# Software-pipelined layer-norm and projection phase across the Vector, Scalar, Tensor and Sync engines, with value-table stores moved to the Scalar queue

A Trainium2 kernel in raw Bass, reviewed for correctness before it was run.

## The reference

~~~python
import numpy as np
import jax
import jax.numpy as jnp
def _softmax(x, axis=-1):
    return jax.nn.softmax(x, axis=axis)
def _gelu(x):
    return jax.nn.gelu(x, approximate=True)
def _silu(x):
    return jax.nn.silu(x)
def _sigmoid(x):
    return jax.nn.sigmoid(x)
def _layernorm(x, axis=-1, eps=1e-05):
    m = jnp.mean(x, axis=axis, keepdims=True)
    v = jnp.var(x, axis=axis, keepdims=True)
    return (x - m) / jnp.sqrt(v + eps)
def _scatter_add(tgt, idx, src, axis=0):
    return tgt.at[idx].add(src)
def _segment_sum(src, seg, n):
    return jax.ops.segment_sum(src, seg, n)
kernel_name = 'mk_adj_preln_d2_adj_r2_c1e627'
def setup_inputs(seed: int=0):
    np.random.seed(seed)
    _w = jnp.asarray
    def _rec_inputs():
        import jax
        import jax.numpy as jnp
        _gk = jax.random.key(seed)
        x = -0.000929 + 1 * jax.random.normal(jax.random.fold_in(_gk, 1), (8192, 128), jnp.float32)
        _w = (1.0 + jnp.arange(8192, dtype=jnp.float32)) ** (-0.5)
        _w = _w / _w.mean()
        _pij = jnp.clip(0.000244141 * _w[:, None] * _w[None, :], 0.0, 1.0)
        _a = jax.random.uniform(jax.random.fold_in(_gk, 2), (8192, 8192)) < _pij
        adj = _a.astype(jnp.int32)
        return (x, adj)
    x, adj = _rec_inputs()
    def _L0_gnn_setup():
        import jax, jax.numpy as jnp
        import numpy as np
        NEG_INF = -1000000000.0
        key = jax.random.key(seed)
        k1, k2, k3, k4 = jax.random.split(key, 4)
        N, Fin, Fout = (4096, 128, 128)
        h = jax.random.normal(k1, (N, Fin), dtype=jnp.float32)
        adj = jax.random.randint(k2, (N, N), 0, 2, dtype=jnp.int32)
        W = jax.random.normal(k3, (Fin, Fout), dtype=jnp.float32) * (1.0 / np.sqrt(Fin))
        a = jax.random.normal(k4, (2 * Fout,), dtype=jnp.float32) * (1.0 / np.sqrt(2 * Fout))
        return {'h': h, 'adj': adj, 'W': W, 'a': a}
    _L0_gnn_all = _L0_gnn_setup()
    _L0_gnn_in = {k: v for k, v in _L0_gnn_all.items() if k in ('W', 'a')}
    del _L0_gnn_all
    def _L1_gnn_setup():
        import jax, jax.numpy as jnp
        import numpy as np
        N = 4096
        D_IN = 128
        D_OUT = 128
        ALPHA = 0.2
        NEG = -9000000000000000.0
        key = jax.random.key(seed)
        k1, k2, k3, k4 = jax.random.split(key, 4)
        input = jax.random.normal(k1, (N, D_IN), dtype=jnp.float32)
        adj = jax.random.randint(k2, (N, N), 0, 2, dtype=jnp.int32)
        lim_w = 1.414 * np.sqrt(6.0 / (D_IN + D_OUT))
        W = jax.random.uniform(k3, (D_IN, D_OUT), jnp.float32, -lim_w, lim_w)
        lim_a = 1.414 * np.sqrt(6.0 / (2 * D_OUT + 1))
        a = jax.random.uniform(k4, (2 * D_OUT, 1), jnp.float32, -lim_a, lim_a)
        return {'input': input, 'adj': adj, 'W': W, 'a': a}
    _L1_gnn_all = _L1_gnn_setup()
    _L1_gnn_in = {k: v for k, v in _L1_gnn_all.items() if k in ('W', 'a')}
    del _L1_gnn_all
    return {'x': x, 'adj': adj, 'L0_gnn_W': _L0_gnn_in['W'], 'L0_gnn_a': _L0_gnn_in['a'], 'L1_gnn_W': _L1_gnn_in['W'], 'L1_gnn_a': _L1_gnn_in['a']}
def reference(x, adj, L0_gnn_W, L0_gnn_a, L1_gnn_W, L1_gnn_a):
    import jax
    import jax.numpy as jnp
    def _L0_gnn_ref(h, adj, W, a):
        import jax, jax.numpy as jnp
        import numpy as np
        NEG_INF = -1000000000.0
        Fout = W.shape[1]
        Wh = h @ W
        a1, a2 = (a[:Fout], a[Fout:])
        s_key = Wh @ a1
        s_qry = Wh @ a2
        e = jax.nn.leaky_relu(s_qry[:, None] + s_key[None, :], negative_slope=0.2)
        scores = jnp.where(adj > 0, e, jnp.float32(NEG_INF))
        attention = jax.nn.softmax(scores, axis=1)
        h_prime = attention @ Wh
        return jax.nn.elu(h_prime)
    def _L1_gnn_ref(input, adj, W, a):
        import jax, jax.numpy as jnp
        import numpy as np
        N = 4096
        D_IN = 128
        D_OUT = 128
        ALPHA = 0.2
        NEG = -9000000000000000.0
        h = input @ W
        a1 = a[:D_OUT, 0]
        a2 = a[D_OUT:, 0]
        e = (h @ a1)[:, None] + (h @ a2)[None, :]
        e = jnp.where(e > 0, e, ALPHA * e)
        e = jnp.where(adj > 0, e, NEG)
        attention = jax.nn.softmax(e, axis=1)
        h_prime = attention @ h
        return jax.nn.elu(h_prime)
    h = jnp.maximum(_layernorm(x, axis=-1), 0.0)
    x = x + _L0_gnn_ref(h, adj, L0_gnn_W, L0_gnn_a)
    h = jnp.maximum(_layernorm(x, axis=-1), 0.0)
    x = x + _L1_gnn_ref(h, adj, L1_gnn_W, L1_gnn_a)
    return x
_drawn_inputs = setup_inputs
def setup_inputs(seed=0):
    import zlib
    import numpy as np
    out = dict(_drawn_inputs(seed))
    spreads = {}
    factors = {}
    for name, (base, spread) in spreads.items():
        noise = np.random.default_rng([zlib.crc32(name.encode()), seed]).standard_normal(out[name].shape)
        drawn = base * np.exp(spread * noise) if base else spread * noise
        out[name] = jnp.asarray(drawn.astype(out[name].dtype))
    for name, factor in factors.items():
        out[name] = (out[name] * factor).astype(out[name].dtype)
    return out
~~~

## The kernel before

This version passed the check below.

Parts that the change does not touch are left out, as marked.

~~~python
from contextlib import ExitStack
import numpy as np
import concourse.bass as bass
from concourse import mybir
from concourse.alu_op_type import AluOpType as ALU
ACT = mybir.ActivationFunctionType
AX = mybir.AxisListType
F32 = mybir.dt.float32
BF16 = mybir.dt.bfloat16
I32 = mybir.dt.int32
U16 = mybir.dt.uint16
P = 128
WORD = 16
NW = P // WORD
FIND = 8
DEAL = 6
OPENING = ((1, 16), (2, 8), (3, 5), (2, 8), (4, 3), (4, 3))
Q, SLIM = 4, 2
CELLS = 16
RING = 4
CH = 4
EPS = 1e-5
ALPHA = 0.2
MASKED = -1e30
FLOOR = -1e28
BLOCK_CODE = 1 << WORD
CONSTANTS = 7
class Chain:
    def __init__(self, eng, sem):
        self.eng, self.sem, self.n = eng, sem, 0
    def done(self, ins):
        ins.then_inc(self.sem, 1)
        self.n += 1
    def wait(self):
        self.eng.wait_ge(self.sem, self.n)
    def link(self, ins):
        self.done(ins)
        self.wait()
    def restart(self):
        if self.n:
            self.wait()
            self.eng.sem_clear(self.sem)
            self.n = 0
def gat_two_layers(nc, x, adj, W0, a0, W1, a1, ident_c, code_c, bitmask_c, block_c, lane_c, iota_c, before_c, out):
    N, F = x.shape
    T = N // P
    T2 = T // 2
    NC2 = T // CH // 2
    LD = 4
    LW = N // LD
    LB = LW // P
    VW = F + 3
    QC, KC, ONE = F, F + 1, F + 2
    VS = VW + 1
    opening = [o for k, o in enumerate(OPENING) if sum(n for n, _ in OPENING[:k + 1]) <= T]
    first_alike = sum(n for n, _ in opening)
    NO = len(opening)
    NP = NO + (T - first_alike) // Q
    SL = max(-(-T // g) * g for g in [SLIM, DEAL] + [g for _, g in opening])
    PW = NW + 1
    NG = -(-T // SLIM)
    table = nc.dram_tensor("value_table", [N, VS], F32, kind="Internal").ap()
    x1 = nc.dram_tensor("x_between_layers", [N, F], F32, kind="Internal").ap()
    layer_in, layer_out = [x, x1], [x1, out]
    with ExitStack() as ctx:
        def sb(name, shape, dt=F32):
            return ctx.enter_context(nc.sbuf_tensor(name, shape, dt))
        def sem(name):
            return ctx.enter_context(nc.semaphore(name))
        def sem2(name):
            return [sem(f"{name}{i}") for i in range(2)]
        ident = sb("ident", [P, P])
        ones = sb("ones", [P, P])
        code_f = sb("code_f", [P, NW])
        code = sb("code", [P, NW], BF16)
        bitmask = sb("bitmask", [P, P], U16)
        blockcode = sb("blockcode", [P, T])
        lane = sb("lane", [P, 1])
        iota = sb("iota", [P, P])
        lanes_before = sb("lanes_before", [P, P])
        Wx = [sb(f"Wx{l}", [P, F + 2]) for l in range(2)]
        acol = [sb(f"acol{l}", [P, 2]) for l in range(2)]
        WT = sb("WT", [P, P])
        xin = sb("xin", [P, 2, CH, F])
        stat = sb("stat", [P, 4, CH])
        hrow = sb("hrow", [P, 2, CH, F])
        vrow = sb("vrow", [P, 2, CH, VS])
        vsum = sb("vsum", [P, CH, VS])
        qcol = sb("qcol", [P, T])
        sumrep = sb("sumrep", [P, VS])
        gathered = sb("gathered", [P, max(RING * CELLS * VS, LD * LW)])
        rows = gathered[:, 0:RING * CELLS * VS].rearrange("p (r c w) -> p r c w", r=RING, c=CELLS)
        adj_in = gathered[:, 0:LD * LW].bitcast(I32).rearrange("p (k n) -> p k n", k=LD)
        occ = sb("occ", [P, T])
        occ01 = sb("occ01", [P, T])
        base = sb("base", [P, T])
        cnt = sb("cnt", [P, 2])
        top = sb("top", [P, NW, FIND])
        topi = sb("topi", [P, NW, FIND], I32)
        rank = sb("rank", [P, 1])
# ... lines 101 to 111 left out
        words = sb("words", [P, T, SL, NW], U16)
        idx = sb("idx", [P, T, SL], U16)
        nfind = sb("nfind", [1, T], I32)
        nslots = sb("nslots", [1, T], I32)
        npair = sb("npair", [1, NP], I32)
        ngather = sb("ngather", [1, NG, NP], I32)
        load = sb("load", [1, T], I32)
        idxs = sb("idxs", [P, RING, CELLS], I32)
        bits = sb("bits", [P, CELLS * P], U16)
        sc = sb("sc", [P, 2, CELLS * P])
        pr = sb("pr", [P, 2, CELLS * P])
        scratch = sc[:, :, :].rearrange("p b c -> p (b c)")
        lane_dist = scratch[:, 0:FIND * P].rearrange("p (s i) -> p s i", s=FIND)
        at_lane = scratch[:, FIND * P:2 * FIND * P].rearrange("p (s i) -> p s i", s=FIND)
        codes = scratch[:, 2 * FIND * P:2 * FIND * P + 2 * NW * T].rearrange("p (b w c) -> p b w c", b=2, w=NW)
        cen = scratch[:, 3 * FIND * P:3 * FIND * P + CH * F].rearrange("p (q f) -> p q f", q=CH)
        gsum = scratch[0:1, 3 * FIND * P:]
        a01 = pr[:, :, :].rearrange("p b c -> p (b c)")[:, 0:N // 2].bitcast(BF16).rearrange("p (k n) -> p k n", k=LD)
        hT = pr[:, :, 0:CH * P]
        kr = sb("kr", [P, 2, Q, P])
        qb = sb("qb", [P, 2, Q, P])
        mb = sb("mb", [P, 2, Q, P])
        found = sb("found", [P, 2, Q])
        m_run = sb("m_run", [P, 2, Q])
        m_new = sb("m_new", [P, 2, Q])
        m_fall = sb("m_fall", [P, 2, Q])
        corr = sb("corr", [P, 2, Q])
        acc = sb("acc", [P, 2, Q, VW])
        empty = sb("empty", [P, 2, Q])
        den = sb("den", [P, 2, Q])
        num = sb("num", [P, 2, Q, F])
# ... lines 143 to 145 left out
        ps = ctx.enter_context(nc.psum_tensor("ps", [P, 8, 512], F32))
        kT = [ps[:, b, :].rearrange("p (t i) -> p t i", t=Q) for b in range(2)]
        mrep = kT
        qrep = [ps[:, 2 + b, :].rearrange("p (t i) -> p t i", t=Q) for b in range(2)]
        prod = [ps[:, 4 + 2 * b:6 + 2 * b, :].rearrange("p k (t w) -> p (k t) w", t=Q // 2)[:, :, 0:VW] for b in range(2)]
        s_const, s_memset, s_W, s_init = sem("s_const"), sem("s_memset"), sem("s_W"), sem("s_init")
        s_wt, s_wts, s_wa, s_was = sem("s_wt"), sem("s_wts"), sem("s_wa"), sem("s_was")
        s_var, s_std = sem2("s_var"), sem2("s_std")
        s_xin, s_h, s_hT, s_hTs = sem2("s_xin"), sem2("s_h"), sem2("s_hT"), sem2("s_hTs")
        s_wh, s_vrow, s_q, s_vs, s_tab = sem2("s_wh"), sem2("s_vrow"), sem2("s_q"), sem2("s_vs"), sem2("s_tab")
        s_sum, s_sumrep = sem("s_sum"), sem("s_sumrep")
        s_adj = [sem(f"s_adj{i}") for i in range(LD)]
        s_conv = [sem(f"s_conv{i}") for i in range(LD)]
        s_pack = [sem(f"s_pack{i}") for i in range(LD)]
        s_code, s_cnt, s_cntT = sem2("s_code"), sem2("s_cnt"), sem2("s_cntT")
        s_relu, s_place, s_dist, s_lane, s_items, s_dealt = sem("s_relu"), sem("s_place"), sem("s_dist"), sem("s_lane"), sem("s_items"), sem("s_dealt")
        s_slots, s_packed = sem("s_slots"), sem("s_packed")
# ... lines 163 to 177 left out
        def each_set(eng, body):
            p = 0
            while p < NP:
                rounds = (NP - 2 - p) // RING if p > NO else 0
                if rounds < 1:
                    body(p, Tiles(p), p % RING, p % 2)
                    p += 1
                    continue
                with eng.Fori(0, rounds) as j:
                    for i in range(p, p + RING):
                        body(j * RING + i, Tiles(j * RING + i), i % RING, i % 2)
# ... lines 189 to 191 left out
        def registers(eng, name, start):
# ... lines 193 to 195 left out
            return regs
        def chunk(dram, c):
            return dram[bass.ds(c * (CH * P), CH * P), :].rearrange("(q p) f -> p q f", p=P)
        def credit(eng, *sems):
            for s in sems:
                eng.sem_inc(s, 1)
        def hold(eng, s, value):
            eng.wait_ge(s, value)
            eng.sem_inc(s_held, 1)
        block = ctx.enter_context(nc.Block())
        @block.sync
        def _(sp):
            for dst, src in ((ident, ident_c), (code_f, code_c), (bitmask, bitmask_c), (blockcode, block_c),
                             (lane, lane_c), (iota, iota_c), (lanes_before, before_c)):
                sp.dma_start(dst[:, :], src).then_inc(s_const, 16)
            for l, (W, a) in enumerate(((W0, a0), (W1, a1))):
                sp.dma_start(Wx[l][:, 0:F], W).then_inc(s_W, 16)
                with nc.allow_non_contiguous_dma(reason="256 numbers"):
                    sp.dma_start(acol[l][:, :], a.rearrange("(s p) -> p s", p=P)).then_inc(s_W, 16)
            def load_x(layer):
                with sp.Fori(0, NC2) as cc:
                    for b in range(2):
                        sp.wait_ge(s_h[b], layer * NC2 + cc + 1)
                        sp.dma_start(xin[:, b], chunk(layer_in[layer], 2 * cc + b)).then_inc(s_xin[b], 16)
                        if b == 1:
                            store_values(layer, cc)
            def store_values(layer, cc):
                for b in range(2):
                    sp.wait_ge(s_vrow[b], layer * NC2 + cc + 2)
                    sp.dma_start(chunk(table, 2 * cc + b), vrow[:, b]).then_inc(s_tab[b], 16)
            def load_adj():
                with sp.Fori(0, T2) as tt:
                    for b in range(2):
                        t = 2 * tt + b
                        for k in range(LD):
                            sp.wait_ge(s_conv[k], t + 1)
                            sp.dma_start(adj_in[:, k], adj[bass.ds(t * P, P), k * LW:(k + 1) * LW]).then_inc(s_adj[k], 16)
            def rows_of(dram, S):
                return dram[bass.ds(S.first * P, S.n * P), :].rearrange("(t i) f -> i t f", t=S.n)
            def residual_and_store(layer):
                def store(p, b):
                    sp.wait_ge(s_fin, layer * NP + p + 3)
                    S = Tiles(p)
                    sp.dma_start(rows_of(layer_out[layer], S), obuf[:, b, 0:S.n]).then_inc(s_out[b], 16)
                def body(p, S, r, b):
                    sp.wait_ge(s_fin, layer * NP + p + 1)
                    sp.dma_start(xres[:, b, 0:S.n], rows_of(layer_in[layer], S)).then_inc(s_xres[b], 16)
                    if isinstance(p, int) and p == 0:
                        return
                    store(p - 1, 1 - b)
                each_set(sp, body)
                store(NP - 1, 1)
                for b in range(2):
                    sp.wait_ge(s_out[b], 16 * (NP // 2) * (layer + 1))
            load_x(0)
            load_adj()
# ... lines 252 to 255 left out
        def _(pool):
            chain = Chain(pool, s_gchain)
            unit = registers(pool, "pool_unit", 1)
            def sum_values(layer):
                chain.link(pool.memset(vsum[:, :, :], 0.0))
                chain.restart()
                with pool.Fori(0, NC2) as cc:
                    for b in range(2):
                        pool.wait_ge(s_vrow[b], layer * NC2 + cc + 2)
                        ins = pool.tensor_tensor(vsum[:, :, 0:VW], vsum[:, :, 0:VW], vrow[:, b, :, 0:VW], ALU.add)
                        chain.link(ins)
                        pool.sem_inc(s_vs[b], 1)
                    chain.restart()
            def gather(layer):
                for b in range(2):
                    pool.wait_ge(s_tab[b], 16 * NC2 * (layer + 1))
                def gather_group(S, r, g):
                    u = pool.snap(unit[r])
                    hold(pool, s_pv[r], u)
                    c = S.n * S.G
                    pool.tensor_copy(idxs[:, r, 0:c].rearrange("p (t s) -> p t s", t=S.n),
                                     idx[:, bass.ds(S.first, S.n), bass.ds(g * S.G, S.G)]).then_inc(s_idx[r], 1)
                    n = [pool.value_load(nslots[0:1, bass.ds(S.first + i, 1)], min_val=1, max_val=T) for i in range(S.n)]
                    hold(pool, s_idx[r], u)
                    for i in range(S.n):
                        for s in range(S.G):
                            at = i * S.G + s
                            with pool.If(n[i] > g * S.G + s):
                                pool.indirect_dma_start(
                                    out=rows[:, r, at, :], out_offset=None, in_=table[:, :],
                                    in_offset=bass.IndirectOffsetOnAxis(ap=idxs[:, r, at:at + 1], axis=0),
                                ).then_inc(s_rows[r], 16)
                    pool.reg_add(unit[r], unit[r], 1)
                def body(p, S, r, b):
                    if isinstance(p, int) and p < RING:
                        pool.wait_ge(s_packed, p + 1)
                    n = pool.value_load(npair[0:1, bass.ds(p, 1)], min_val=1, max_val=T)
                    with pool.Fori(0, (n + S.G - 1) // S.G) as g:
                        gather_group(S, r, g)
                each_set(pool, body)
            credit(pool, *s_vs)
            pool.memset(words[:, :, :, :], 2 ** WORD - 1).then_inc(s_slots, 1)
            pool.memset(idx[:, :, :], 0).then_inc(s_slots, 1)
            pool.wait_ge(s_init, 1)
            sum_values(0)
            pool.wait_ge(s_packed, 1)
            gather(0)
            sum_values(1)
            gather(1)
        @block.scalar
        def _(act):
            unit = registers(act, "act_unit", 1)
            landed = registers(act, "act_landed", 0)
            def project(layer):
                with act.Fori(0, NC2) as cc:
                    c = layer * NC2 + cc
                    for b in range(2):
                        act.wait_ge(s_var[b], c + 1)
                        act.activation(stat[:, 2, :], stat[:, 2, :], ACT.Sqrt).then_inc(s_std[b], 1)
                        act.wait_ge(s_hT[b], c + 2)
                        act.activation(hT[:, b, :], ps[:, b, :], ACT.Copy).then_inc(s_hTs[b], 1)
                        with act.If(c > 0):
                            hold(act, s_tab[b], 16 * c)
                        act.wait_ge(s_wh[b], c + 1)
                        act.wait_ge(s_vs[b], c + 1)
                        act.wait_ge(s_q[b], c + 1)
                        wh = ps[:, 2 + 2 * b:4 + 2 * b, :].rearrange("p k (h w) -> p (k h) w", h=2)
                        act.activation(vrow[:, b, :, 0:F + 2], wh[:, :, 0:F + 2], ACT.Copy).then_inc(s_vrow[b], 1)
                        act.wait_ge(s_vrow[b], c + 2)
                        act.activation(qcol[:, bass.ds((2 * cc + b) * CH, CH)], vrow[:, b, :, QC], ACT.Copy).then_inc(s_q[b], 1)
            def attend(layer):
                def score(p, S, r, b, g):
                    more = act.value_load(ngather[0:1, bass.ds(g, 1), bass.ds(p, 1)], min_val=0, max_val=16 * S.n * S.G)
                    act.reg_add(landed[r], landed[r], more)
                    act.wait_ge(s_rows[r], act.snap(landed[r]))
                    for i in range(S.n):
                        for s in range(S.G):
                            ins = act.activation(S.cells(sc[:, b])[:, i, s, :], qrep[b][:, i, :], ACT.Identity,
                                                 bias=rows[:, r, i * S.G + s, KC:KC + 1])
                    ins.then_inc(s_zq[r], 1)
                def spread_query(S, b):
                    act.activation(qb[:, b, 0:S.n], qcol[:, bass.ds(S.first, S.n)][:, :, None].to_broadcast([P, S.n, P]),
                                   ACT.Copy).then_inc(s_qb, 1)
                def exponential(S, r, b):
                    act.activation(pr[:, b, 0:S.n * S.G * P], sc[:, b, 0:S.n * S.G * P], ACT.Exp).then_inc(s_p[r], 1)
                def exponentials(S, r, b):
                    u = act.snap(unit[r])
                    act.wait_ge(s_d[r], u)
                    exponential(S, r, b)
                    act.sem_inc(s_corr[r], 1)
                    act.reg_add(unit[r], unit[r], 1)
                def later_groups(p, S, r, b, n):
                    with act.Fori(1, (n + S.G - 1) // S.G) as g:
                        score(p, S, r, b, g)
                        u = act.snap(unit[r])
# ... lines 351 to 392 left out
            def pack():
                turn = act.alloc_register("act_turn")
                act.reg_mov(turn, 1)
                def lanes():
                    u = act.snap(turn)
                    act.wait_ge(s_place, u)
                    for s in range(FIND):
                        ins = act.activation(lane_dist[:, s, :], iota[:, :], ACT.Abs, bias=less_lane[:, s:s + 1])
                    ins.then_inc(s_dist, 1)
                    act.wait_ge(s_dist, u)
                    act.activation(at_lane[:, :, :], lane_dist[:, :, :], ACT.Relu, bias=1.0, scale=-1.0).then_inc(s_lane, 1)
                    act.reg_add(turn, turn, 1)
                def convert(t):
# ... lines 406 to 408 left out
                    act.wait_ge(s_relu, t + 1)
                    act.activation(a01[:, 1, :], a01[:, 1, :], ACT.Sign).then_inc(s_conv[1], 1)
                def further_lanes(t):
                    if T > FIND:
# ... lines 413 to 418 left out
                lanes()
                with act.Fori(2, T) as t:
                    convert(t)
                    further_lanes(t - 2)
# ... lines 423 to 425 left out
                further_lanes(T - 1)
            credit(act, *s_hTs, *s_vrow, *s_q)
            project(0)
            pack()
# ... lines 430 to 434 left out
        def _(dve):
            chain = Chain(dve, s_vchain)
            unit = registers(dve, "dve_unit", 1)
            def init():
                dve.memset(ones[:, :], 1.0).then_inc(s_memset, 1)
                chain.done(dve.memset(vrow[:, :, :, VW - 1:VS], 1.0))
                chain.done(dve.memset(acc[:, :, :, :], 0.0))
                dve.wait_ge(s_const, 16 * CONSTANTS)
                chain.link(dve.tensor_copy(code[:, :], code_f[:, :]))
                dve.sem_inc(s_init, 1)
                for l in range(2):
                    dve.wait_ge(s_wt, l + 1)
                    dve.tensor_copy(WT[:, :], ps[:, 0, 0:P]).then_inc(s_wts, 1)
                    dve.wait_ge(s_wa, l + 1)
                    qh = 1 - l
                    dve.tensor_copy(Wx[l][:, F:F + 1], ps[:, 1, qh:qh + 1]).then_inc(s_was, 1)
                    dve.tensor_copy(Wx[l][:, F + 1:F + 2], ps[:, 1, 1 - qh:2 - qh]).then_inc(s_was, 1)
                chain.restart()
            def layernorm(layer):
                with dve.Fori(0, NC2) as cc:
                    c = layer * NC2 + cc
                    for b in range(2):
                        xb = xin[:, b]
                        mean, var, std, rstd = (stat[:, i, :] for i in range(4))
                        dve.wait_ge(s_xin[b], 16 * (c + 1))
                        chain.link(dve.tensor_reduce(var, xb, AX.X, ALU.add))
                        chain.link(dve.tensor_scalar(mean, var, 1.0 / F, None, ALU.mult))
                        chain.link(dve.tensor_tensor(cen, xb, stat[:, 0, :, None].to_broadcast([P, CH, F]), ALU.subtract))
                        dve.wait_ge(s_hT[b], c + 1)
                        chain.link(dve.tensor_tensor(hrow[:, b], cen, cen, ALU.mult))
                        chain.link(dve.tensor_reduce(var, hrow[:, b], AX.X, ALU.add))
                        chain.link(dve.tensor_scalar(std, var, 1.0 / F, EPS, ALU.mult, ALU.add))
                        dve.sem_inc(s_var[b], 1)
                        dve.wait_ge(s_std[b], c + 1)
                        chain.link(dve.reciprocal(rstd, std))
                        dve.scalar_tensor_tensor(hrow[:, b], cen, 0.0, stat[:, 3, :, None].to_broadcast([P, CH, F]),
                                                 ALU.max, ALU.mult).then_inc(s_h[b], 1)
                    chain.restart()
            def value_sums(layer):
                dve.wait_ge(s_sum, layer + 1)
                dve.tensor_copy(sumrep[:, 0:VW], ps[:, 7, 0:VW]).then_inc(s_sumrep, 1)
                dve.wait_ge(s_sumrep, layer + 1)
            deal = registers(dve, "dve_deal", 1)[0]
            def places(b):
                chain.link(dve.tensor_scalar(unused[:, :], iota[:, 0:FIND], cnt[:, b:b + 1], float(T * P), ALU.is_ge, ALU.mult))
                chain.link(dve.scalar_tensor_tensor(place[:, :], iota[:, 0:FIND], rank[:, 0:1], unused[:, :], ALU.add, ALU.add))
                chain.done(dve.tensor_scalar(to_lane[:, :], place[:, :], P - 1, None, ALU.bitwise_and))
                chain.done(dve.tensor_scalar(to_slot[:, :], place[:, :], P.bit_length() - 1, None, ALU.logical_shift_right))
                chain.wait()
                chain.link(dve.tensor_scalar(less_lane[:, :], to_lane[:, :], -1.0, None, ALU.mult))
                dve.sem_inc(s_place, 1)
            def find(b):
                for w in range(NW):
                    chain.done(dve.max(top[:, w, :], codes[:, b, w, :]))
                chain.wait()
                chain.link(dve.tensor_copy(topi[:, :, :], top[:, :, :]))
                parts = topi[:, :, :].bitcast(U16).rearrange("p w (s h) -> p s w h", h=2)
                chain.done(dve.tensor_copy(item[:, :, 0:NW], parts[:, :, :, 0]))
                chain.done(dve.tensor_scalar(item[:, :, NW], parts[:, :, 0, 1], float(P), lane[:, 0:1], ALU.mult, ALU.add))
            def send_items():
                chain.link(dve.tensor_tensor(at_slot[:, :, :], to_slot[:, :, None].to_broadcast([P, FIND, DEAL]),
                                             iota[:, None, 0:DEAL].to_broadcast([P, FIND, DEAL]), ALU.is_equal))
                dve.tensor_tensor(items[:, :, :, :], item[:, :, None, :].to_broadcast([P, FIND, DEAL, PW]),
                                  at_slot[:, :, :, None].to_broadcast([P, FIND, DEAL, PW]), ALU.mult).then_inc(s_items, 1)
            def take_dealt():
                dve.wait_ge(s_dealt, dve.snap(deal))
                dve.reg_add(deal, deal, 1)
            def dealt_at(e):
                return dealt[:, bass.ds(e * DEAL, DEAL), :]
            dealt_ps = ps[:, 4, 0:DEAL * PW].rearrange("p (s w) -> p s w", s=DEAL)
            def keep_dealt(t, e):
                chain.done(dve.tensor_scalar(words[:, bass.ds(t, 1), bass.ds(e * DEAL, DEAL), :].rearrange("p t s w -> p (t s) w"),
                                             dealt_at(e)[:, :, 0:NW], -1.0, float(2 ** WORD - 1), ALU.mult, ALU.add))
                chain.done(dve.tensor_copy(idx[:, bass.ds(t, 1), bass.ds(e * DEAL, DEAL)].rearrange("p t s -> p (t s)"),
# ... lines 509 to 545 left out
            def pack():
                def convert(t, k):
                    dve.wait_ge(s_adj[k], 16 * (t + 1))
                    dve.wait_ge(s_pack[k], t + 1)
                    dve.tensor_scalar(a01[:, k, :], adj_in[:, k, :], 0.0, None, ALU.is_gt).then_inc(s_conv[k], 1)
                def count_slots(t, b):
                    pc = ps[:, 2 + b, :]
# ... lines 553 to 568 left out
                def body(t, b, before, after):
# ... lines 570 to 576 left out
                    if before:
                        chain.wait()
                        chain.done(dve.scalar_tensor_tensor(base[:, :], occ[:, :], 0.0, blockcode[:, :], ALU.is_gt, ALU.mult))
                        chain.link(dve.tensor_scalar(occ01[:, :], occ[:, :], 0.0, None, ALU.is_gt))
                        dve.tensor_reduce(cnt[:, 1 - b:2 - b], occ01[:, :], AX.X, ALU.add).then_inc(s_cnt[1 - b], 1)
                        dve.tensor_tensor(codes[:, 1 - b], pk.rearrange("p (c w) -> p w c", w=NW),
                                          base[:, None, :].to_broadcast([P, NW, T]), ALU.add).then_inc(s_code[1 - b], 1)
                    if after:
                        convert(t, 2)
# ... lines 586 to 621 left out
            def attend(layer):
                def mask_and_max(p, S, r, b, g):
# ... lines 624 to 633 left out
                    chain.link(dve.scalar_tensor_tensor(x, x, ALPHA, x, ALU.mult, ALU.max))
                    dve.tensor_reduce(kr[:, b, 0:S.n], S.cells(sc[:, b]).rearrange("p t s i -> p t i s"), AX.X, ALU.max).then_inc(s_kr[r], 1)
                def row_max(S, r, b, first):
                    u = dve.snap(unit[r])
# ... lines 638 to 643 left out
                    else:
                        chain.link(dve.tensor_tensor(new, found[:, b, 0:S.n], run, ALU.max))
                        dve.tensor_tensor(m_fall[:, b, 0:S.n], run, new, ALU.subtract).then_inc(s_fall[r], 1)
                        dve.wait_ge(s_fall[r], u)
                        chain.link(dve.tensor_copy(run, new))
                    dve.tensor_copy(mb[:, b, 0:S.n], run[:, :, None].to_broadcast([P, S.n, P])).then_inc(s_mb[r], 1)
                def less_max(S, r, b, later=False):
                    u = dve.snap(unit[r])
# ... lines 652 to 655 left out
                    x = S.cells(sc[:, b])
                    dve.tensor_tensor(x, x, mrep[b][:, 0:S.n, None, :].to_broadcast([P, S.n, S.G, P]), ALU.subtract).then_inc(s_d[r], 1)
                    dve.reg_add(unit[r], unit[r], 1)
                def accumulate(S, r, b):
# ... lines 660 to 678 left out
                def add_residual(p, S, b):
                    x = num[:, b, 0:S.n]
                    dve.wait_ge(s_em, layer * NP + p + 1)
                    chain.link(dve.scalar_tensor_tensor(x, x, 0.0, hmin[:, b, 0:S.n], ALU.max, ALU.add))
                    dve.wait_ge(s_xres[b], 16 * (layer * (NP // 2) + half(p) + 1))
                    if layer or not isinstance(p, int) or p > 1:
                        dve.wait_ge(s_out[b], 16 * (layer * (NP // 2) + half(p)))
                    dve.scalar_tensor_tensor(obuf[:, b, 0:S.n], x, -1.0, xres[:, b, 0:S.n], ALU.add, ALU.add).then_inc(s_fin, 1)
                def body(p, S, r, b):
                    r1, b1, later = (r - 1) % RING, 1 - b, not (isinstance(p, int) and p == 0)
                    S1 = Tiles(p - 1) if later else None
                    mask_and_max(p, S, r, b, 0)
                    if later:
                        normalise(S1, r1, b1)
                    row_max(S, r, b, True)
                    if later:
                        add_residual(p - 1, S1, b1)
                    less_max(S, r, b)
                    n = dve.value_load(npair[0:1, bass.ds(p, 1)], min_val=1, max_val=T)
                    chain.restart()
                    if T > S.G:
                        with dve.If(n > S.G):
                            with dve.Fori(1, (n + S.G - 1) // S.G) as g:
                                accumulate(S, r, b)
                                mask_and_max(p, S, r, b, g)
                                row_max(S, r, b, False)
                                less_max(S, r, b, True)
                                chain.restart()
                each_set(dve, body)
                S = Tiles(NP - 1)
                normalise(S, (NP - 1) % RING, (NP - 1) % 2)
                add_residual(NP - 1, S, (NP - 1) % 2)
                chain.restart()
            credit(dve, *s_h, *s_conv, *s_code, s_fin, s_fin)
            init()
            layernorm(0)
            value_sums(0)
            dve.wait_ge(s_slots, 2)
            pack()
            attend(0)
            layernorm(1)
            value_sums(1)
            attend(1)
        @block.tensor
        def _(pe):
            unit = registers(pe, "pe_unit", 1)
            deal, turn = registers(pe, "pe_deal", 1)[0:2]
            def weights():
                pe.wait_ge(s_const, 16 * CONSTANTS)
                pe.wait_ge(s_memset, 1)
                pe.wait_ge(s_W, 16 * 4)
                for l in range(2):
                    if l:
                        pe.wait_ge(s_was, 2 * l)
                    pe.transpose(ps[:, 0, 0:P], Wx[l][:, 0:F], ident[:, :]).then_inc(s_wt, 1)
                    pe.wait_ge(s_wts, l + 1)
                    pe.matmul(ps[:, 1, 0:2], WT[:, :], acol[l][:, :], start=True, stop=True).then_inc(s_wa, 1)
                pe.wait_ge(s_was, 4)
            def project(layer):
                with pe.Fori(0, NC2) as cc:
                    c = layer * NC2 + cc
                    for b in range(2):
                        pe.wait_ge(s_h[b], c + 2)
                        pe.wait_ge(s_hTs[b], c + 1)
                        for q in range(CH):
                            ins = pe.transpose(ps[:, b, q * P:(q + 1) * P], hrow[:, b, q, :], ident[:, :])
                        ins.then_inc(s_hT[b], 1)
                        pe.wait_ge(s_hTs[b], c + 2)
                        pe.wait_ge(s_vrow[b], c + 1)
                        for q in range(CH):
                            ins = pe.matmul(ps[:, 2 + 2 * b + q // 2, (q % 2) * 256:(q % 2) * 256 + F + 2],
                                            hT[:, b, q * P:(q + 1) * P], Wx[layer][:, :], start=True, stop=True)
                        ins.then_inc(s_wh[b], 1)
                for b in range(2):
                    pe.wait_ge(s_vs[b], NC2 * (layer + 1) + 1)
                for q in range(CH):
                    ins = pe.matmul(ps[:, 7, 0:VW], ones[:, :], vsum[:, q, 0:VW], start=(q == 0), stop=(q == CH - 1))
                ins.then_inc(s_sum, 1)
                pe.wait_ge(s_sumrep, layer + 1)
            def pack():
                def words_of(t, b):
                    third = not isinstance(t, int) or t > 1
                    if third:
                        deal_out()
                    pe.wait_ge(s_code[b], half(t) + 1)
                    for k in range(LD):
                        pe.wait_ge(s_conv[k], t + 2)
                        for c in range(LB):
                            at = (k * LB + c) * NW
                            ins = pe.matmul(ps[:, b, at:at + NW], a01[:, k, c * P:(c + 1) * P], code[:, :],
                                            start=True, stop=True)
                        ins.then_inc(s_pack[k], 1)
                        if k == 0 and (third or t == 1):
                            counts_of(t - 1, 1 - b)
                        if k == 0 and third:
                            further_deals(t - 2)
                def counts_of(t, b):
                    pe.wait_ge(s_cnt[b], half(t) + 1)
                    n = cnt[:, b:b + 1]
                    pe.transpose(ps[0:1, 2 + b, 0:P], n, ident[:, :])
                    pe.matmul(ps[:, 2 + b, P:P + 1], lanes_before[:, :], n, start=True, stop=True)
                    pe.matmul(ps[0:1, 2 + b, P + 1:P + 2], n, ones[:, 0:1], start=True, stop=True).then_inc(s_cntT[b], 1)
                def deal_out():
                    d, u = pe.snap(deal), pe.snap(turn)
                    pe.wait_ge(s_items, d)
                    pe.wait_ge(s_lane, u)
                    for s in range(FIND):
                        ins = pe.matmul(ps[:, 4, 0:DEAL * PW], at_lane[:, s, :], items[:, s].rearrange("p d w -> p (d w)"),
                                        start=(s == 0), stop=(s == FIND - 1))
                    ins.then_inc(s_dealt, 1)
                    pe.reg_add(deal, deal, 1)
                def further_deals(t):
# ... lines 791 to 819 left out
            def attend(layer):
                def group(S, r, b, first_of=None):
# ... lines 822 to 825 left out
                    for i in range(S.n):
                        ins = pe.transpose(kT[b][:, i, :], kr[:, b, i, :], ident[:, :])
                    ins.then_inc(s_kT[r], 1)
                    pe.wait_ge(s_mb[r], u)
                    for i in range(S.n):
                        ins = pe.matmul(mrep[b][:, i, :], mb[:, b, i, :], ident[:, :], start=True, stop=True)
                    ins.then_inc(s_mrep[r], 1)
                    pe.wait_ge(s_p[r], u)
                    weights = S.cells(pr[:, b])
                    for i in range(S.n):
                        for s in range(S.G):
                            ins = pe.matmul(prod[b][:, i, :], weights[:, i, s, :], rows[:, r, i * S.G + s, 0:VW],
                                            start=(s == 0), stop=(s == S.G - 1))
                    ins.then_inc(s_pv[r], 1)
                    pe.reg_add(unit[r], unit[r], 1)
                def spread_query(p, b):
                    pe.wait_ge(s_qb, layer * NP + p + 1)
                    for i in range(Tiles(p).n):
                        ins = pe.matmul(qrep[b][:, i, :], qb[:, b, i, :], ident[:, :], start=True, stop=True)
                    ins.then_inc(s_qrep, 1)
                def body(p, S, r, b):
                    if isinstance(p, int) and p == 0:
# ... lines 848 to 862 left out
def kernel(x, adj, L0_gnn_W, L0_gnn_a, L1_gnn_W, L1_gnn_a):
# ... lines 864 to 866 left out
    T = x.shape[0] // P
# ... lines 868 to 882 left out
    args = [nc.dram_tensor(k, a.shape, mybir.dt.from_np(a.dtype), kind="ExternalInput").ap() for k, a in arrays.items()]
    out = nc.dram_tensor("out_x", x.shape, F32, kind="ExternalOutput").ap()
# ... lines 885 to 887 left out
~~~

## The change

The layer-norm and projection phase used to run one chunk at a time through Vector, Scalar and Tensor. The change splits each engine's work into stages (`centre`/`scale`, `roots`/`transposed`/`values`, `transposes`/`products`) and staggers them with a prologue, a loop of `NC2 - 1` trips and an epilogue, so that the two chunk buffers overlap. To allow this, `stat` and `cen` get one copy per buffer, and the next `x` load is released as soon as `centre` has finished with `xin`. Each value-table store is issued from the Scalar queue right after its rows are written, which frees Sync to run ahead.

~~~diff
--- before.py
+++ after.py
@@ -81,9 +81,9 @@
         Wx = [sb(f"Wx{l}", [P, F + 2]) for l in range(2)]
         acol = [sb(f"acol{l}", [P, 2]) for l in range(2)]
         WT = sb("WT", [P, P])
         xin = sb("xin", [P, 2, CH, F])
-        stat = sb("stat", [P, 4, CH])
+        stat = sb("stat", [P, 2, 4, CH])
         hrow = sb("hrow", [P, 2, CH, F])
         vrow = sb("vrow", [P, 2, CH, VS])
         vsum = sb("vsum", [P, CH, VS])
         qcol = sb("qcol", [P, T])
@@ -123,9 +123,9 @@
         scratch = sc[:, :, :].rearrange("p b c -> p (b c)")
         lane_dist = scratch[:, 0:FIND * P].rearrange("p (s i) -> p s i", s=FIND)
         at_lane = scratch[:, FIND * P:2 * FIND * P].rearrange("p (s i) -> p s i", s=FIND)
         codes = scratch[:, 2 * FIND * P:2 * FIND * P + 2 * NW * T].rearrange("p (b w c) -> p b w c", b=2, w=NW)
-        cen = scratch[:, 3 * FIND * P:3 * FIND * P + CH * F].rearrange("p (q f) -> p q f", q=CH)
+        cen = scratch[:, 2 * FIND * P:2 * FIND * P + 2 * CH * F].rearrange("p (b q f) -> p b q f", b=2, q=CH)
         gsum = scratch[0:1, 3 * FIND * P:]
         a01 = pr[:, :, :].rearrange("p b c -> p (b c)")[:, 0:N // 2].bitcast(BF16).rearrange("p (k n) -> p k n", k=LD)
         hT = pr[:, :, 0:CH * P]
         kr = sb("kr", [P, 2, Q, P])
@@ -214,16 +214,10 @@
                     sp.dma_start(acol[l][:, :], a.rearrange("(s p) -> p s", p=P)).then_inc(s_W, 16)
             def load_x(layer):
                 with sp.Fori(0, NC2) as cc:
                     for b in range(2):
-                        sp.wait_ge(s_h[b], layer * NC2 + cc + 1)
+                        sp.wait_ge(s_var[b], layer * NC2 + cc + 1)
                         sp.dma_start(xin[:, b], chunk(layer_in[layer], 2 * cc + b)).then_inc(s_xin[b], 16)
-                        if b == 1:
-                            store_values(layer, cc)
-            def store_values(layer, cc):
-                for b in range(2):
-                    sp.wait_ge(s_vrow[b], layer * NC2 + cc + 2)
-                    sp.dma_start(chunk(table, 2 * cc + b), vrow[:, b]).then_inc(s_tab[b], 16)
             def load_adj():
                 with sp.Fori(0, T2) as tt:
                     for b in range(2):
                         t = 2 * tt + b
@@ -306,24 +300,43 @@
         def _(act):
             unit = registers(act, "act_unit", 1)
             landed = registers(act, "act_landed", 0)
             def project(layer):
-                with act.Fori(0, NC2) as cc:
+                def roots(cc, b):
+                    act.wait_ge(s_var[b], layer * NC2 + cc + 2)
+                    act.activation(stat[:, b, 2, :], stat[:, b, 2, :], ACT.Sqrt).then_inc(s_std[b], 1)
+                def transposed(cc, b):
+                    act.wait_ge(s_hT[b], layer * NC2 + cc + 2)
+                    act.activation(hT[:, b, :], ps[:, b, :], ACT.Copy).then_inc(s_hTs[b], 1)
+                def values(cc, b):
                     c = layer * NC2 + cc
-                    for b in range(2):
-                        act.wait_ge(s_var[b], c + 1)
-                        act.activation(stat[:, 2, :], stat[:, 2, :], ACT.Sqrt).then_inc(s_std[b], 1)
-                        act.wait_ge(s_hT[b], c + 2)
-                        act.activation(hT[:, b, :], ps[:, b, :], ACT.Copy).then_inc(s_hTs[b], 1)
+                    if isinstance(c, int):
+                        if c:
+                            act.wait_ge(s_tab[b], 16 * c)
+                    else:
                         with act.If(c > 0):
                             hold(act, s_tab[b], 16 * c)
-                        act.wait_ge(s_wh[b], c + 1)
-                        act.wait_ge(s_vs[b], c + 1)
-                        act.wait_ge(s_q[b], c + 1)
-                        wh = ps[:, 2 + 2 * b:4 + 2 * b, :].rearrange("p k (h w) -> p (k h) w", h=2)
-                        act.activation(vrow[:, b, :, 0:F + 2], wh[:, :, 0:F + 2], ACT.Copy).then_inc(s_vrow[b], 1)
-                        act.wait_ge(s_vrow[b], c + 2)
-                        act.activation(qcol[:, bass.ds((2 * cc + b) * CH, CH)], vrow[:, b, :, QC], ACT.Copy).then_inc(s_q[b], 1)
+                    act.wait_ge(s_wh[b], c + 1)
+                    act.wait_ge(s_vs[b], c + 1)
+                    act.wait_ge(s_q[b], c + 1)
+                    wh = ps[:, 2 + 2 * b:4 + 2 * b, :].rearrange("p k (h w) -> p (k h) w", h=2)
+                    act.activation(vrow[:, b, :, 0:F + 2], wh[:, :, 0:F + 2], ACT.Copy).then_inc(s_vrow[b], 1)
+                    act.wait_ge(s_vrow[b], c + 2)
+                    act.activation(qcol[:, bass.ds((2 * cc + b) * CH, CH)], vrow[:, b, :, QC], ACT.Copy).then_inc(s_q[b], 1)
+                    act.dma_start(chunk(table, 2 * cc + b), vrow[:, b]).then_inc(s_tab[b], 16)
+                roots(0, 0)
+                roots(0, 1)
+                transposed(0, 0)
+                with act.Fori(0, NC2 - 1) as cc:
+                    roots(cc + 1, 0)
+                    transposed(cc, 1)
+                    values(cc, 0)
+                    roots(cc + 1, 1)
+                    transposed(cc + 1, 0)
+                    values(cc, 1)
+                transposed(NC2 - 1, 1)
+                values(NC2 - 1, 0)
+                values(NC2 - 1, 1)
             def attend(layer):
                 def score(p, S, r, b, g):
                     more = act.value_load(ngather[0:1, bass.ds(g, 1), bass.ds(p, 1)], min_val=0, max_val=16 * S.n * S.G)
                     act.reg_add(landed[r], landed[r], more)
@@ -450,27 +463,38 @@
                     dve.tensor_copy(Wx[l][:, F:F + 1], ps[:, 1, qh:qh + 1]).then_inc(s_was, 1)
                     dve.tensor_copy(Wx[l][:, F + 1:F + 2], ps[:, 1, 1 - qh:2 - qh]).then_inc(s_was, 1)
                 chain.restart()
             def layernorm(layer):
-                with dve.Fori(0, NC2) as cc:
+                def centre(cc, b):
                     c = layer * NC2 + cc
-                    for b in range(2):
-                        xb = xin[:, b]
-                        mean, var, std, rstd = (stat[:, i, :] for i in range(4))
-                        dve.wait_ge(s_xin[b], 16 * (c + 1))
-                        chain.link(dve.tensor_reduce(var, xb, AX.X, ALU.add))
-                        chain.link(dve.tensor_scalar(mean, var, 1.0 / F, None, ALU.mult))
-                        chain.link(dve.tensor_tensor(cen, xb, stat[:, 0, :, None].to_broadcast([P, CH, F]), ALU.subtract))
-                        dve.wait_ge(s_hT[b], c + 1)
-                        chain.link(dve.tensor_tensor(hrow[:, b], cen, cen, ALU.mult))
-                        chain.link(dve.tensor_reduce(var, hrow[:, b], AX.X, ALU.add))
-                        chain.link(dve.tensor_scalar(std, var, 1.0 / F, EPS, ALU.mult, ALU.add))
-                        dve.sem_inc(s_var[b], 1)
-                        dve.wait_ge(s_std[b], c + 1)
-                        chain.link(dve.reciprocal(rstd, std))
-                        dve.scalar_tensor_tensor(hrow[:, b], cen, 0.0, stat[:, 3, :, None].to_broadcast([P, CH, F]),
-                                                 ALU.max, ALU.mult).then_inc(s_h[b], 1)
+                    xb, cb = xin[:, b], cen[:, b]
+                    mean, var, std = (stat[:, b, i, :] for i in range(3))
+                    dve.wait_ge(s_h[b], c + 1)
+                    dve.wait_ge(s_xin[b], 16 * (c + 1))
+                    chain.link(dve.tensor_reduce(var, xb, AX.X, ALU.add))
+                    chain.link(dve.tensor_scalar(mean, var, 1.0 / F, None, ALU.mult))
+                    chain.link(dve.tensor_tensor(cb, xb, stat[:, b, 0, :, None].to_broadcast([P, CH, F]), ALU.subtract))
+                    dve.wait_ge(s_hT[b], c + 1)
+                    chain.link(dve.tensor_tensor(hrow[:, b], cb, cb, ALU.mult))
+                    chain.link(dve.tensor_reduce(var, hrow[:, b], AX.X, ALU.add))
+                    chain.link(dve.tensor_scalar(std, var, 1.0 / F, EPS, ALU.mult, ALU.add))
+                    dve.sem_inc(s_var[b], 1)
+                def scale(cc, b):
+                    dve.wait_ge(s_std[b], layer * NC2 + cc + 1)
+                    chain.link(dve.reciprocal(stat[:, b, 3, :], stat[:, b, 2, :]))
+                    dve.scalar_tensor_tensor(hrow[:, b], cen[:, b], 0.0, stat[:, b, 3, :, None].to_broadcast([P, CH, F]),
+                                             ALU.max, ALU.mult).then_inc(s_h[b], 1)
+                centre(0, 0)
+                with dve.Fori(0, NC2 - 1) as cc:
+                    centre(cc, 1)
+                    scale(cc, 0)
+                    centre(cc + 1, 0)
+                    scale(cc, 1)
                     chain.restart()
+                centre(NC2 - 1, 1)
+                scale(NC2 - 1, 0)
+                scale(NC2 - 1, 1)
+                chain.restart()
             def value_sums(layer):
                 dve.wait_ge(s_sum, layer + 1)
                 dve.tensor_copy(sumrep[:, 0:VW], ps[:, 7, 0:VW]).then_inc(s_sumrep, 1)
                 dve.wait_ge(s_sumrep, layer + 1)
@@ -708,9 +732,9 @@
                 S = Tiles(NP - 1)
                 normalise(S, (NP - 1) % RING, (NP - 1) % 2)
                 add_residual(NP - 1, S, (NP - 1) % 2)
                 chain.restart()
-            credit(dve, *s_h, *s_conv, *s_code, s_fin, s_fin)
+            credit(dve, *s_h, *s_var, *s_conv, *s_code, s_fin, s_fin)
             init()
             layernorm(0)
             value_sums(0)
             dve.wait_ge(s_slots, 2)
@@ -734,22 +758,32 @@
                     pe.wait_ge(s_wts, l + 1)
                     pe.matmul(ps[:, 1, 0:2], WT[:, :], acol[l][:, :], start=True, stop=True).then_inc(s_wa, 1)
                 pe.wait_ge(s_was, 4)
             def project(layer):
-                with pe.Fori(0, NC2) as cc:
+                def transposes(cc, b):
                     c = layer * NC2 + cc
-                    for b in range(2):
-                        pe.wait_ge(s_h[b], c + 2)
-                        pe.wait_ge(s_hTs[b], c + 1)
-                        for q in range(CH):
-                            ins = pe.transpose(ps[:, b, q * P:(q + 1) * P], hrow[:, b, q, :], ident[:, :])
-                        ins.then_inc(s_hT[b], 1)
-                        pe.wait_ge(s_hTs[b], c + 2)
-                        pe.wait_ge(s_vrow[b], c + 1)
-                        for q in range(CH):
-                            ins = pe.matmul(ps[:, 2 + 2 * b + q // 2, (q % 2) * 256:(q % 2) * 256 + F + 2],
-                                            hT[:, b, q * P:(q + 1) * P], Wx[layer][:, :], start=True, stop=True)
-                        ins.then_inc(s_wh[b], 1)
+                    pe.wait_ge(s_h[b], c + 2)
+                    pe.wait_ge(s_hTs[b], c + 1)
+                    for q in range(CH):
+                        ins = pe.transpose(ps[:, b, q * P:(q + 1) * P], hrow[:, b, q, :], ident[:, :])
+                    ins.then_inc(s_hT[b], 1)
+                def products(cc, b):
+                    c = layer * NC2 + cc
+                    pe.wait_ge(s_hTs[b], c + 2)
+                    pe.wait_ge(s_vrow[b], c + 1)
+                    for q in range(CH):
+                        ins = pe.matmul(ps[:, 2 + 2 * b + q // 2, (q % 2) * 256:(q % 2) * 256 + F + 2],
+                                        hT[:, b, q * P:(q + 1) * P], Wx[layer][:, :], start=True, stop=True)
+                    ins.then_inc(s_wh[b], 1)
+                transposes(0, 0)
+                with pe.Fori(0, NC2 - 1) as cc:
+                    transposes(cc, 1)
+                    products(cc, 0)
+                    transposes(cc + 1, 0)
+                    products(cc, 1)
+                transposes(NC2 - 1, 1)
+                products(NC2 - 1, 0)
+                products(NC2 - 1, 1)
                 for b in range(2):
                     pe.wait_ge(s_vs[b], NC2 * (layer + 1) + 1)
                 for q in range(CH):
                     ins = pe.matmul(ps[:, 7, 0:VW], ones[:, :], vsum[:, q, 0:VW], start=(q == 0), stop=(q == CH - 1))
~~~

## The check

The check is the build for the chip, then a run in the instruction-level simulator with its race detector on. The run must end, and the outputs must be finite and agree with the reference within bounds. The ways it can end:

A. it passes
B. a data race: two accesses to the same memory (SBUF, PSUM or DRAM) that nothing orders, a PSUM bank conflict among them
C. a semaphore race: a wait that different increments can meet, or an increment or clear that is not ordered with a wait and can change what the wait sees
D. deadlock or hang: instructions wait on each other for ever, whether the build finds the cycle, the simulator stops, or the run times out
E. NaN or inf turns up in an output or on the way
F. wrong values: finite, but they differ from the reference by more than the check allows
G. a read of memory that was never written or still holds another tile's data, or an access out of bounds
H. the build refuses the kernel: no space, an operand or instruction that the hardware rules do not allow, or a check of the builder such as low-precision accumulation
I. the chip stops the program with an error

## The review, before the run

Sizes: N = 8192, T = 64, NC2 = 8. Each pipelined loop therefore makes 7 trips between its prologue and epilogue.

**Vector chain semaphore (least trust).** `Chain.n` is a Python counter, while `Fori` traces its body once and repeats it at run time. The waits inside a body are correct on every trip only if the semaphore stands, at each entry, at the value that `n` had when the body was emitted; for a body that ends in `chain.restart()`, both must be 0 on entry.
- `init()` ends with `chain.restart()`, so `layernorm(0)` starts at 0.
- `centre(0, 0)` then runs six `chain.link` calls before the loop, leaving `n = 6` and `s_vchain` = 6. No `chain.restart()` stands between it and `with dve.Fori(0, NC2 - 1) as cc:`.
- The body has 6 + 1 + 6 + 1 = 14 links, so its waits are emitted as 7 to 20.
- Trip 0 enters at 6 and meets every wait. Its closing `chain.restart()` waits for 20 and clears the semaphore.
- Trip 1 enters at 0. The first `tensor_reduce` of `centre(1, 1)` raises `s_vchain` to 1, and the emitted wait is still `>= 7`. Only Vector increments this semaphore, and Vector is standing at that wait.

The other loops keep the rule. `sum_values` calls `chain.restart()` after its memset and before `Fori`, and `attend` calls it before its inner `Fori`. The old `layernorm` had no link ahead of its loop.

The rest then stops too:
- Scalar waits in `roots(1, 1)` for `s_var[1] >= 3`, which stays at 2.
- Tensor waits in `transposes(1, 0)` for `s_h[0] >= 3`.
- Sync waits for `s_var[1] >= 3` before the load of chunk (2, 1).
- Pool waits for `s_vrow[1] >= 2`, because `values(0, 1)` is never reached.

**Stage order, chain aside.** The staggered orders contain no cycle. `centre(cc+1, 0)` needs `transposes(cc, 0)`, which needs `scale(cc, 0)`, issued earlier on Vector. `scale(cc, 1)` needs `roots(cc, 1)`, issued in the prologue or the preceding Scalar trip.

**xin.** Both reads are linked before `dve.sem_inc(s_var[b], 1)`. With the new credit, Sync's wait for `layer * NC2 + cc + 1` means the previous `centre` has finished. Scalar's `+ 2` allows for the same credit.

**stat and cen.** These are now one copy per buffer. `dve.wait_ge(s_h[b], c + 1)` in `centre` protects both from the previous `scale`.

**cen alias.** It covers scratch 2048 to 3072, exactly where `codes` lies. `codes` is written after `value_sums(0)`, whose `s_sum` follows every `s_h`. In layer 1 the region is `sc[:, 1, 0:1024]`. By the visible Tensor code, the last exponential that reads it precedes `s_pv`. The body of `normalise` is not shown, but it must already consume that product.

**hrow.** `s_hT[b] >= c + 1` holds the square until the previous transposes are done. The matching credit on Tensor lies in omitted, unchanged lines.

**hT.** `transposed(cc+1, 0)` follows `values(cc, 0)`, which waited for `s_wh`. `transposed(cc, 1)` follows `values(cc-1, 1)`. The products have therefore read `hT` before it is overwritten.

**PSUM.** Banks 0 and 1 are guarded by `s_hTs`. Banks 2 to 5 are guarded by `s_vrow`.

**vrow and the table.** The store follows `act.wait_ge(s_vrow[b], c + 2)`, so the rows are complete. The next write waits for `s_tab[b] >= 16 * c`, so one store per buffer is in flight. This is the one-semaphore-per-slot discipline that the Trainium skill's "DMA: Bandwidth & Descriptors" asks for. Layer 1 stores follow Scalar's waits on `s_rows`, so layer 0 gathers have landed.

**Early adjacency loads.** Sync now reaches `load_adj` sooner. `adj_in` lies in `gathered`, which nothing else uses until Vector clears `rows` at the end of `pack`.

**Numerics and shapes.** The arithmetic is unchanged. `mean`, `var`, `std` and `rstd` keep indices 0 to 3.

Chances: A 3%, B 2%, C 2%, D 90%, E 0.5%, F 1%, G 0.5%, H 0.7%, I 0.3%.

Forecast: D

## The result

The version deadlocked.

~~~text
DeadlockException: Deadlock detected!
simulate(): machine quiescent with 10 timeline(s) still parked — deadlock:
  core 0 I-14561: parked on SemWait { wait: SyncWait { sync_type: semaphore, id: 114, ant_name: Some("s_h0"), wait_mode: sem_ge_reg, wait_value: None, wait_reg: Some("PE_tmp_14558") }, receive_overhead_ns: 12 }
  core 0 I-17686: parked on SemWait { wait: SyncWait { sync_type: semaphore, id: 109, ant_name: Some("s_var1"), wait_mode: sem_ge_reg, wait_value: None, wait_reg: Some("SP_tmp_68") }, receive_overhead_ns: 0 }
  core 0 I-481: parked on SemWait { wait: SyncWait { sync_type: semaphore, id: 123, ant_name: Some("s_vrow1"), wait_mode: sem_ge_reg, wait_value: None, wait_reg: Some("Pool_tmp_474") }, receive_overhead_ns: 35 }
  core 0 I-483: parked on DeviceAcquire { device: Engine { engine: Pool, component: WAIT_STAGE }, role: OTHER, parts: DeviceParts { mask: 65535, mode: 0 } }
  core 0 I-5027: parked on SemWait { wait: SyncWait { sync_type: semaphore, id: 109, ant_name: Some("s_var1"), wait_mode: sem_ge_reg, wait_value: None, wait_reg: Some("Activation_tmp_4987") }, receive_overhead_ns: 8 }
  core 0 I-5029: parked on DeviceAcquire { device: Engine { engine: Activation, component: WAIT_STAGE }, role: OTHER, parts: DeviceParts { mask: 65535, mode: 0 } }
  core 0 I-5031: parked on DeviceAcquire { device: Engine { engine: Activation, component: WAIT_STAGE }, role: OTHER, parts: DeviceParts { mask: 65535, mode: 0 } }
  core 0 I-9330: parked on SemWait { wait: SyncWait { sync_type: semaphore, id: 216, ant_name: Some("s_vchain"), wait_mode: sem_ge_imm, wait_value: Some(7), wait_reg: None }, receive_overhead_ns: 7 }
  core 0 I-9332: parked on DeviceAcquire { device: Engine { engine: DVE, component: WAIT_STAGE }, role: OTHER, parts: DeviceParts { mask: 65535, mode: 0 } }
  core 0 I-9334: parked on DeviceAcquire { device: Engine { engine: DVE, component: WAIT_STAGE }, role: OTHER, parts: DeviceParts { mask: 65535, mode: 0 } }
  Core 0: DVE waits for an instruction of its own.
  The program has branches, so an instruction said to be still to come may never run.
  Core 0: DVE is stuck at I-9330 (TensorScalarPtr, kernel.py:474): s_vchain (Sem216) is 1 and must be >= 7. DVE I-9328 (TensorReduce, kernel.py:473) adds 1 on each pass of its loop, and DVE is stuck in that loop at I-9330; 1148 more instructions would add to it.
  Core 0: PL is stuck at I-481 (TensorTensor, kernel.py:259): s_vrow1 (Sem123) is 1 and must be >= 2. ACT I-5041 (Activation, kernel.py:322) would add 1, but comes 7 instructions after I-5027, where ACT is stuck; 3 more instructions would add to it.
[cut]
~~~

## The repair

A later version passed the same check. Against the failing version:

~~~diff
--- before.py
+++ after.py
@@ -478,18 +478,19 @@
                     chain.link(dve.tensor_reduce(var, hrow[:, b], AX.X, ALU.add))
                     chain.link(dve.tensor_scalar(std, var, 1.0 / F, EPS, ALU.mult, ALU.add))
                     dve.sem_inc(s_var[b], 1)
                 def scale(cc, b):
                     dve.wait_ge(s_std[b], layer * NC2 + cc + 1)
                     chain.link(dve.reciprocal(stat[:, b, 3, :], stat[:, b, 2, :]))
                     dve.scalar_tensor_tensor(hrow[:, b], cen[:, b], 0.0, stat[:, b, 3, :, None].to_broadcast([P, CH, F]),
                                              ALU.max, ALU.mult).then_inc(s_h[b], 1)
                 centre(0, 0)
+                chain.restart()
                 with dve.Fori(0, NC2 - 1) as cc:
                     centre(cc, 1)
                     scale(cc, 0)
                     centre(cc + 1, 0)
                     scale(cc, 1)
                     chain.restart()
                 centre(NC2 - 1, 1)
                 scale(NC2 - 1, 0)
                 scale(NC2 - 1, 1)
~~~

## Why

`Chain` keeps its count `n` in Python. `link` emits a wait for the value of `n` at that moment, while `restart` waits, clears the semaphore and sets `n` to 0. A `Fori` body is emitted once and repeated at run time, so its waits are fixed numbers. They hold on every trip only if the semaphore stands at the same value at each entry.

**The lines.** `centre(0, 0)` now stands ahead of `with dve.Fori(0, NC2 - 1) as cc:`. `init()` ended in `chain.restart()`, so `centre(0, 0)` starts at 0, and its six `chain.link` calls leave both `n` and `s_vchain` at 6. No restart follows. The body links 6 + 1 + 6 + 1 = 14 times, so its waits are emitted as 7 to 20, and the `chain.restart()` at its end waits for 20 and clears.

**The events.** Trip 0 enters at 6, meets 7 to 20, and clears to 0. Trip 1 enters at 0.
1. The first linked instruction of `centre(cc, 1)`, `chain.link(dve.tensor_reduce(var, xb, AX.X, ALU.add))`, raises the semaphore to 1.
2. The wait emitted after it, carried by the next instruction, `chain.link(dve.tensor_scalar(mean, var, 1.0 / F, None, ALU.mult))`, still asks for 7.

In code order the waiter is that `tensor_scalar`. All further increments of `s_vchain` stand after it on the same Vector engine, so Vector waits for itself. The tool prints this: "s_vchain (Sem216) is 1 and must be >= 7" and "DVE waits for an instruction of its own." On trip 0 the same wait would have seen 7, so a value of 1 places the stop after the clear.

**The other parked engines follow from it.** At the stop, `s_var[1]` has its credit and `centre(0, 1)`, which makes 2. `s_h[0]` has its credit and `scale(0, 0)`, also 2.
- Scalar, in its first loop trip, waits in `roots(cc + 1, 1)` for `s_var[1]` to reach 3.
- Scalar therefore never reaches `values(cc, 1)`, which comes later in that trip, so `s_vrow[1]` stays at its credit of 1. Pool needs 2, as printed.
- Tensor waits in `transposes(cc + 1, 0)` for `s_h[0]` to reach 3.
- Sync waits for `s_var[1]` to reach 3 before the load with `cc` = 2, `b` = 1.

**The repair.** It adds one line, `chain.restart()`, between `centre(0, 0)` and the loop. That line waits for 6, clears `s_vchain` and sets `n` to 0. The body's waits become 1 to 14, and each trip enters at 0 and ends with a clear. The clear is ordered, since only Vector raises this semaphore and all six increments have been waited for. `layernorm` is traced once per layer, so the line serves both layers. It cures the fault: the waits now match the increments on every trip.

Everything else in the change stayed as it was in the version that passed. The second copies of `stat` and `cen`, the `s_var` credit, the new load condition, the stores issued from Scalar and the staggered stage orders did not have to change. The stagger on Vector matters only in that it put `centre(0, 0)` ahead of the loop without a restart. Whether the overlap makes the phase faster is not shown.

## On a chip

It would do harm on a chip: Vector would stand at a wait that only its own later instructions could meet, and the execution would end in a timeout (not run on a chip). This rests on the code and on the Trainium skill's "Debugging Trainium Hangs", which gives unsatisfiable semaphore waits as a cause of kernel hangs.

## The review in hindsight

The review named the fault, the letter and the printed numbers of `s_vchain`. The deciding step was to treat `Chain.n` as a trace-time count and ask what it holds at loop entry: "leaving `n = 6` and `s_vchain` = 6". Counting 14 links then gave fixed waits of 7 to 20, and following the clear into trip 1 gave the value 1 against `>= 7`.

Checking only trip 0 would have passed this loop, because every wait is met there. Comparing it with the older loops also helped: `sum_values` restarts the chain between its memset and its `Fori`.

Its list of what stops next agrees with the parked waits on `s_var1`, `s_h0` and `s_vrow1`. The areas it closed as safe, among them the stage order, the buffer copies and the moved stores, stayed unchanged in the version that passed.

## What to carry to other kernels

When a loop is turned into prologue, body and epilogue, check every counter kept at trace time: at the entry of each trip, not only the first, its semaphore must stand at the value that the counter had when the body was emitted. A prologue that increments such a counter needs the counter and its semaphore brought back to 0 between it and the loop if the body ends by clearing (here by a restart: a wait for all its increments, then the clear). Trace the second trip with real numbers, because the first can meet every wait.
